# A change to a kernel

A Trainium2 kernel in Tile for eight cores. Each change is traced through the code before it is run; then its result is given, and at the end why.

## The reference

~~~python
import numpy as np
import jax
import jax.numpy as jnp
def _softmax(x, axis=-1):
    return jax.nn.softmax(x, axis=axis)
def _gelu(x):
    return jax.nn.gelu(x, approximate=True)
def _silu(x):
    return jax.nn.silu(x)
def _sigmoid(x):
    return jax.nn.sigmoid(x)
def _layernorm(x, axis=-1, eps=1e-05):
    m = jnp.mean(x, axis=axis, keepdims=True)
    v = jnp.var(x, axis=axis, keepdims=True)
    return (x - m) / jnp.sqrt(v + eps)
def _scatter_add(tgt, idx, src, axis=0):
    return tgt.at[idx].add(src)
def _segment_sum(src, seg, n):
    return jax.ops.segment_sum(src, seg, n)
kernel_name = 'mk_rec_standalone_d1_rec_r8_607844'
def setup_float32(seed: int=0):
    np.random.seed(seed)
    _w = jnp.asarray
    def _rec_inputs():
        import jax
        import jax.numpy as jnp
        _rk = jax.random.key(0)
        r_feature_emb = -0.000292821 + 1.00034 * jax.random.normal(jax.random.fold_in(_rk, 1), (2048, 32, 64), jnp.float32)
        return r_feature_emb
    r_feature_emb = _rec_inputs()
    def _L0_rec_setup():
        import jax, jax.numpy as jnp
        import numpy as np
        NUM_FIELDS = 32
        EMBED_DIM = 64
        INTERACT_DIM = NUM_FIELDS * (NUM_FIELDS - 1) // 2
        key = jax.random.key(0)
        k1, k2 = jax.random.split(key)
        feature_emb = jax.random.normal(k1, (256, NUM_FIELDS, EMBED_DIM), dtype=jnp.float32)
        std = float(np.sqrt(2.0 / (EMBED_DIM + EMBED_DIM)))
        bilinear_W = jax.random.normal(k2, (INTERACT_DIM, EMBED_DIM, EMBED_DIM), dtype=jnp.float32) * std
        return {'feature_emb': feature_emb, 'bilinear_W': bilinear_W}
    _L0_rec_all = _L0_rec_setup()
    _L0_rec_in = {k: v for k, v in _L0_rec_all.items() if k in ('bilinear_W',)}
    del _L0_rec_all
    return {'r_feature_emb': r_feature_emb, 'L0_rec_bilinear_W': _L0_rec_in['bilinear_W']}
def reference_float32(r_feature_emb, L0_rec_bilinear_W):
    import jax
    import jax.numpy as jnp
    def _L0_rec_ref(feature_emb, bilinear_W):
        import jax, jax.numpy as jnp
        import numpy as np
        NUM_FIELDS = 32
        EMBED_DIM = 64
        INTERACT_DIM = NUM_FIELDS * (NUM_FIELDS - 1) // 2
        nf = feature_emb.shape[1]
        i_idx, j_idx = jnp.triu_indices(nf, k=1)
        v_i = feature_emb[:, i_idx, :]
        v_j = feature_emb[:, j_idx, :]
        proj = jnp.einsum('bpd,pde->bpe', v_i, bilinear_W)
        return proj * v_j
    y = _L0_rec_ref(r_feature_emb, L0_rec_bilinear_W)
    return y
_drawn_inputs = setup_float32
def setup_float32(seed=0):
    import zlib
    import numpy as np
    out = dict(_drawn_inputs(seed))
    spreads = {}
    factors = {}
    for name, (base, spread) in spreads.items():
        noise = np.random.default_rng([zlib.crc32(name.encode()), seed]).standard_normal(out[name].shape)
        drawn = base * np.exp(spread * noise) if base else spread * noise
        out[name] = jnp.asarray(drawn.astype(out[name].dtype))
    for name, factor in factors.items():
        out[name] = (out[name] * factor).astype(out[name].dtype)
    return out
def setup_inputs():
    return {k: jnp.asarray(v).astype(jnp.bfloat16) for k, v in setup_float32(0).items()}
def reference(**inputs):
    out = reference_float32(**{k: v.astype(jnp.float32) for k, v in inputs.items()})
    return jax.tree.map(lambda v: v.astype(jnp.bfloat16), out)
~~~

## The kernel

This version passes the check below.

~~~python
from concourse import mybir
from concourse.libnrt import PhysicalAddress, get_dma_mask_from_physical, logical_to_physical_core_id
from concourse.masks import make_identity
NF, D = 32, 64
OFF = [sum(NF - 1 - k for k in range(i)) for i in range(NF)]
NP = NF * (NF - 1) // 2
NQ = NF // 2
T = 2
RP = 8
NB = 8
NEAR = 4
UNITS = [(0, 4, 0, 1), (0, 4, 1, 1), (4, 4, 0, 1), (4, 4, 1, 1)] + [(p, 8, 0, 2) for p in range(8, NP, 8)]
FIRST_STORES = [
    [],
    [],
    [],
    [(0, 0, 1), (1, 0, 1), (2, 0, 0)],
    [(0, 1, 4), (4, 0, 1, 0), (1, 1, 4), (0, 4, 8), (2, 1, 4), (4, 0, 1, 1), (3, 1, 4), (1, 4, 8)],
    [(2, 4, 8), (3, 4, 8), (5, 0, 1), (4, 1, 4)],
    [(5, 1, 4), (4, 4, 8), (6, 0, 4), (5, 4, 8)],
    [(7, 0, 4), (6, 4, 8), (7, 4, 8)],
    [(8, 0, 4), (8, 4, 8)],
]
AHEAD = 4
INFLIGHT = 4
SIGNAL = 2
FORWARDER = 1
GROUPS = [[q] for q in range(1, 11)] + [list(range(11, NQ))]
BF = mybir.dt.bfloat16
F32 = mybir.dt.float32
def input_shard_spec():
    return {"r_feature_emb": (("core_b", "core_a", "hbm"), None, None)}
def segments(p0, p1):
    segs = []
    for i in range(NF - 1):
        a, b = max(p0, OFF[i]), min(p1, OFF[i] + NF - 1 - i)
        if a < b:
            segs.append((i, i + 1 + a - OFF[i], a, b))
    return segs
def kernel(tc, ins, outs):
    nc = tc.nc
    x, w, out = ins["r_feature_emb"], ins["L0_rec_bilinear_W"], outs[0]
    width = [NF - 1 - 2 * q for q in range(NQ)]
    wbase = [0, 0] + [sum(width[1:q]) for q in range(2, NQ)]
    unit_of = [min(u for u, (p0, n, _, _) in enumerate(UNITS) if p0 + n > OFF[2 * q]) for q in range(NQ)]
    last = len(UNITS) - 1
    load_at = [3] + [unit_of[g[0]] - AHEAD for g in GROUPS]
    forward_at = [5] + [unit_of[g[0]] - AHEAD + 1 for g in GROUPS]
    done_at = [at + 2 for at in forward_at]
    order = mybir.DependencyInfo(mybir.DependencyClass.NoSync, mybir.DependencyReason.SCHED_ONLY)
    sync = mybir.DependencyInfo(mybir.DependencyClass.Sync, mybir.DependencyReason.DATA)
    with (
        tc.sbuf_pool(name="const", bufs=1) as const,
        tc.psum_pool(name="ps", bufs=5) as ps,
        tc.psum_pool(name="pst", bufs=2) as pst,
    ):
        ident = const.tile([128, 128], BF, name="ident")
        warm = const.tile([128, 1], BF, name="warm")
        v = const.tile([128, T, NF, D], BF, name="v")
        vt = const.tile([128, NQ, T, 128], BF, name="vt")
        w0 = const.tile([128, width[0], D], BF, name="w0")
        w1 = const.tile([128, width[0], D], BF, name="w1")
        wt = const.tile([128, sum(width[1:]), D], BF, name="wt")
        twin = const.tile([128, T, 8 * T * RP * D], BF, name="twin")
        recv = [
            twin[:, k - 2] if k in (2, 3) else const.tile([128, 8 * T * RP * D], BF, name=f"recv{k}")[:]
            for k in range(NB)
        ]
        def weights(i, c, n):
            q, h = i // 2, 64 * (i % 2)
            return ((w0, w1)[i] if q == 0 else wt)[h:h + 64, wbase[q] + c:wbase[q] + c + n, :]
        def wload(eng, i, c, n):
            p = min(OFF[i], NP - 1) + c
            return eng.dma_start(out=weights(i, c, n), in_=w[p:p + n].rearrange("p d e -> d p e"))
        def xload(eng, f0, f1, t0=0, t1=T):
            return eng.dma_start(
                out=v[:, t0:t1, f0:f1, :],
                in_=x[128 * t0:128 * t1, f0:f1, :].rearrange("(t p) f d -> p t f d", p=128),
            )
        def group(f):
            if f == 0:
                return w1[64:128]
            c, n = wbase[GROUPS[f - 1][0]], sum(width[q] for q in GROUPS[f - 1])
            return wt[:, c:c + n, :]
        def transposes(q, copy, t0=0, t1=T, behind=None):
            pt = pst.tile([128, T, 128], BF, name="pt")
            for t in range(t0, t1):
                flip = nc.tensor.transpose(
                    pt[:, t], v[:, t, 2 * q:2 * q + 2, :].rearrange("p f d -> p (f d)"), ident[:]
                )
                if behind is not None:
                    tc.add_manual_dep(flip.ins, behind.ins.name, order, reason="after the earlier units")
            copy(out=vt[:, q, t0:t1], in_=pt[:, t0:t1])
        make_identity(nc, ident[:])
        nc.scalar.copy(out=warm[:], in_=ident[:, 0:1])
        xload(nc.sync, 0, 5)
        wload(nc.sync, 0, 0, 8)
        xload(nc.sync, 5, 17)
        wload(nc.sync, 0, 8, 8)
        xload(nc.sync, 17, 25)
        transposes(0, nc.vector.tensor_copy, 0, 1)
        transposes(0, nc.scalar.copy, 1, 2)
        muls = []
        with tc.collective(
            replica_groups=[list(range(8))],
            sems=2 * NB + INFLIGHT + 6,
            shared_outs=recv + [wt[:], w1[64:128]],
        ) as cc:
            arrivals, credit = cc.sems[:NB], cc.sems[NB:2 * NB]
            sent = cc.sems[2 * NB:2 * NB + INFLIGHT]
            wsem, wsent, told = cc.sems[-6:-2], cc.sems[-2], cc.sems[-1]
            def view(u):
                _, n, _, nt = UNITS[u]
                return recv[u % NB][:, :8 * nt * n * D].rearrange("p (s t f) -> p s t f", s=8, t=nt)
            def store(u, s0, s1, half=None):
                p0, n, t0, nt = UNITS[u]
                if nt == T:
                    to = out[256 * s0:256 * s1, p0:p0 + n, :].rearrange("(s p) q e -> p s (q e)", p=128)
                    of = view(u)[:, s0:s1].rearrange("p s t f -> p (s t) f")
                else:
                    to = out[:, p0:p0 + n, :].rearrange("(s t p) q e -> p s t (q e)", t=T, p=128)[:, s0:s1, t0]
                    of = view(u)[:, s0:s1, 0]
                if s1 == 0:
                    to = out[0:256, p0:p0 + n, :].rearrange("(t p) q e -> p t (q e)", p=128)
                    of = twin[:, :, 0:n * D]
                if half is not None:
                    to, of = to[:, half:half + 1], of[:, half:half + 1]
                nc.sync.dma_start(out=to, in_=of)
            for u, (p0, n, t0, nt) in enumerate(UNITS):
                k, slot, first = u % NB, view(u), None
                for q in range(1, NQ):
                    if max(4, unit_of[q] - 2) == u:
                        transposes(q, nc.scalar.copy, behind=mm)
                for t in range(t0, t0 + nt):
                    for i, j, a, b in segments(p0, p0 + n):
                        acc = ps.tile([128, RP * D], F32, name="acc")
                        mm = nc.tensor.matmul(
                            acc[:, :(b - a) * D],
                            lhsT=vt[64 * (i % 2):64 * (i % 2) + 64, i // 2, t],
                            rhs=weights(i, a - OFF[i], b - a).rearrange("p q e -> p (q e)"),
                            start=True, stop=True,
                        )
                        mul = nc.vector.tensor_mul(
                            slot[:, 0, t - t0, (a - p0) * D:(b - p0) * D],
                            acc[:, :(b - a) * D],
                            v[:, t, j:j + b - a, :].rearrange("p f d -> p (f d)"),
                        )
                        first = first or mul
                muls.append(mul)
                for arm in tc.SwitchCoreId([mybir.EngineType.Pool, mybir.EngineType.SP], n=128):
                    rank, base = arm.logical % 8, arm.logical - arm.logical % 8
                    late = []
                    if u == (1 if rank else 0):
                        late.append((wload(nc.sync, 0, 16, 15), mul))
                    if u == (4 if rank else 0):
                        late.append((xload(nc.sync, 25, 32), first))
                    for load, behind in late if rank else ():
                        tc.add_manual_dep(load.ins, behind.ins.name, sync, reason="behind the first results")
                    if rank == 0:
                        if u >= NB:
                            cc.remote_sem_update_broadcast(credit[k], release=[slot[:, 1:8]], local_sem=told)
                            cc.wait_inc(credit[k], SIGNAL, acquire_for_writing=[warm[:]])
                        for f, at in enumerate(forward_at):
                            if at == u:
                                cc.wait_inc(wsem[f % 4], 8, acquire=[group(f)])
                        if u < len(FIRST_STORES):
                            for e, s0, s1, *half in FIRST_STORES[u]:
                                if 1 < s1 <= NEAR:
                                    cc.wait_inc(arrivals[e % NB], 8 * (NEAR - 1), acquire=[view(e)[:, 1:NEAR]])
                                elif s1 == 8:
                                    cc.wait_inc(credit[e % NB], 8 * (8 - NEAR), acquire=[view(e)[:, NEAR:8]])
                                store(e, s0, s1, *half)
                        else:
                            cc.wait_inc(arrivals[k], 8 * 7, acquire=[slot[:, 1:8]])
                            store(u, 0, 8)
                        if u == last:
                            cc.wait_inc(
                                told, (last + 1 - NB) * nc.gpsimd.remote_dma_broadcast_local_sem_inc,
                                block_collective=True, acquire_for_writing=[warm[:]],
                            )
                        continue
                    pa = PhysicalAddress.from_phys(logical_to_physical_core_id(base, arm.node_id_4))
                    reach = get_dma_mask_from_physical(arm.pa.phys, pa.phys)
                    shard = 4 * (rank >> 1 & 1) + 2 * (rank >> 2) + (rank & 1)
                    mask = 0x00ff if reach == 0xffff else reach
                    assert reach & mask == mask and mask.bit_count() == 8
                    here = dict(pid=pa.pnc, routing_id=pa.rid, dma_engine_mask=mask)
                    for f, at in enumerate(load_at):
                        if at == u:
                            pieces = (
                                [(1, 0, 16), (1, 16, 15)] if f == 0
                                else [(i, 0, width[i // 2]) for q in GROUPS[f - 1] for i in (2 * q, 2 * q + 1)]
                            )
                            for piece in pieces:
                                load = wload(nc.sync, *piece)
                                tc.add_manual_dep(load.ins, muls[u].ins.name, sync, reason="pace the loads")
                    if u >= NB:
                        cc.wait_inc(credit[k], SIGNAL, block_collective=True)
                    if u >= INFLIGHT:
                        cc.wait_inc(
                            sent[u % INFLIGHT], 8, block_collective=True,
                            acquire_for_writing=[view(u - INFLIGHT)[:, 0]],
                        )
                    cc.remote_dma(
                        slot[:, shard], slot[:, 0], local_sem=sent[u % INFLIGHT],
                        remote_sem=(arrivals if u >= len(FIRST_STORES) or shard < NEAR else credit)[k], **here,
                    )
                    for f in range(len(forward_at)) if rank == FORWARDER else ():
                        if done_at[f] == u:
                            cc.wait_inc(wsent, 8, block_collective=True, acquire_for_writing=[group(f)])
                    for f in range(len(forward_at)) if rank == FORWARDER else ():
                        if forward_at[f] == u:
                            cc.remote_dma(group(f), group(f), remote_sem=wsem[f % 4], local_sem=wsent, **here)
                    if u == last:
                        for e in range(u - INFLIGHT + 1, u + 1):
                            cc.wait_inc(
                                sent[e % INFLIGHT], 8, block_collective=True,
                                acquire_for_writing=[view(e)[:, 0]],
                            )
            nc.sync.clobber_nop(
                [nc.sync.lower_ap(t) for t in [r for k, r in enumerate(recv) if k != last % NB] + [warm[:], wt[:], w1[64:128]]]
            )
            nc.sync.keepalive_nop([nc.sync.lower_ap(recv[last % NB])])
~~~

## The check

Each version is built for the chip and then run in the instruction-level simulator with its race detector on. The run must end, and the outputs must be finite and agree with the reference within bounds. A version can fail by a data race, a semaphore race, a deadlock, NaN or inf, wrong values, a read of memory that it has not written, or a refusal by the build. The simulator fills memory that was never written with NaN and refuses most reads of bytes that still belong to an earlier tile. Tile gives a tile its slot at its first write; tiles of one tag take their slots in the order in which the code first writes them, while other ready work may be reordered; a deadlock over slots is found when the kernel is built. The race detector takes semaphore waits and drains, with what follows from them, as order. Queue order serves between TensorE's matmuls and transposes, except in the row-tile case below; on another engine it does not order a compute instruction's write after an earlier compute instruction's read, whatever the distance. It also counts as data races, when nothing orders them, two engines on one PSUM bank and 32-partition quadrant, reads included; two matmuls from different row tiles of one tiling mode into one bank and quadrant; and two Pool instructions in which different Q7 cores both read or both write the same 16 partitions, the cores being counted from each operand's start partition. A wait on an engine's compute instruction covers its earlier compute instructions. Most reads of SBUF or PSUM bytes last written under another tensor's name are refused, padding included.

## Change 1, to the kernel above

~~~diff
--- before.py
+++ after.py
@@ -100,7 +100,7 @@
         xload(nc.sync, 17, 25)
         transposes(0, nc.vector.tensor_copy, 0, 1)
         transposes(0, nc.scalar.copy, 1, 2)
-        muls = []
+        muls, puts = [], []
         with tc.collective(
             replica_groups=[list(range(8))],
             sems=2 * NB + INFLIGHT + 6,
@@ -125,7 +125,10 @@
                     of = twin[:, :, 0:n * D]
                 if half is not None:
                     to, of = to[:, half:half + 1], of[:, half:half + 1]
-                nc.sync.dma_start(out=to, in_=of)
+                put = nc.sync.dma_start(out=to, in_=of)
+                for before in puts[-1:]:
+                    tc.add_manual_dep(put.ins, before.ins.name, order, reason="as listed")
+                puts.append(put)
             for u, (p0, n, t0, nt) in enumerate(UNITS):
                 k, slot, first = u % NB, view(u), None
                 for q in range(1, NQ):
@@ -156,6 +159,7 @@
                         late.append((xload(nc.sync, 25, 32), first))
                     for load, behind in late if rank else ():
                         tc.add_manual_dep(load.ins, behind.ins.name, sync, reason="behind the first results")
+                    puts.clear()
                     if rank == 0:
                         if u >= NB:
                             cc.remote_sem_update_broadcast(credit[k], release=[slot[:, 1:8]], local_sem=told)
~~~

### Trace

1. Hunks in order.
 - Hunk 1: `muls = []` becomes `muls, puts = [], []`; a Python list, no memory touched.
 - Hunk 2: in `store`, the DMA's handle is kept as `put`; `for before in puts[-1:]` adds a manual edge of kind `order` (NoSync, SCHED_ONLY) from the previous listed store; then `puts.append(put)`. Queue touched: SP. No buffer, semaphore, shape or index changes.
 - Hunk 3: `puts.clear()` inside each `SwitchCoreId` arm, before `if rank == 0`.

2. Hunk 1: is `muls` still right? `muls.append(mul)` and `muls[u].ins.name` see the same list. `puts` is bound before `store` is called, and `store` only reads and appends to it, so no local-name error. Closed.

3. Hunk 2, direction of the edge. The passing call `tc.add_manual_dep(flip.ins, behind.ins.name, order, ...)` puts the flip after `behind`. The new call `add_manual_dep(put.ins, before.ins.name, order, ...)` therefore puts the new store after the older one. `dma_start` returns an object with `.ins`, as `load.ins` of `wload` shows. Both ends are `nc.sync` DMAs, so a NoSync edge has one issuing queue to be realised on.

4. Can an edge cross arms? Without the clear, the first store of one arm would be tied to the last store of another core's arm. `puts.clear()` runs at the top of every arm, before any `store`, so `puts[-1:]` is empty for the first store of that arm. Trips:
 - u=0..2: lists empty, no edge.
 - u=3, a rank-0 arm: (0,0,1), then (1,0,1) after it, then (2,0,0) after that: two edges. The next rank-0 arm starts empty again.
 - u=4: eight stores, seven edges.
 - u=5: four stores, three edges; u=8: two stores, one edge.
 - u=9 to `last`: one `store(u, 0, 8)` per arm, no edge.
 Arms with rank 1 to 7 call no `store`. No edge leaves its arm or its unit.

5. Does an edge close a cycle in the scheduler? Every edge runs from an earlier traced store to a later one. The waits, `cc.wait_inc(arrivals[...])` and `cc.wait_inc(credit[...])`, are traced before the store that reads their acquired view. Data edges run forward also. All edges agree with program order, so the graph stays acyclic.

6. Does the stricter queue create a hang between cores? At u=4 the own-data store (4,0,1,0) now sits behind (0,1,4), (1,1,4) and (0,4,8), hence behind foreign arrivals of units 0 and 1. Do those senders need anything from that store? Senders of units 0 to 7 skip `if u >= NB`, so no credit is needed; they wait on their own `sent` and on weights from their own loads and the forwarder. Rank 0 gives nothing to them there.
 First credit: at u=8, `remote_sem_update_broadcast(credit[0], release=[slot[:, 1:8]])` needs the reads of unit 0's foreign slices, issued at u=4. The stores (8,0,4) and (8,4,8), which need unit 8's sends, are traced after that release in the same arm. At u=9 the release of slot 1 needs (1,1,4) and (1,4,8), both at u=4. Slot 7's release at u=15 needs (7,4,8) of u=7. No release waits on a store that waits on that release. Closed by the release standing ahead of the stores.

7. Slot reuse by own results: the muls of u=8 overwrite `slot[:, 0]` of slot 0, read by (0,0,1) at u=3 and, as unit 0's slices 1 to 3, by (0,1,4) at u=4; slot 4 is overwritten at u=12, after reads in u=4 and u=5. The delayed stores remain earlier in trace, so the wait is forward only. `twin[:, :, 0:n * D]` in (2,0,0) holds units 2 and 3 at n=4: 256 elements per half, written by the muls of u=2 and u=3 before the store. Unchanged.

8. Is a needed wait lost? The Trainium skill's DMA page says that completion on one issuing engine is not FIFO, so a NoSync edge must not stand in for a data wait. Here consecutive stores only read SBUF and write disjoint blocks of `out`: different `p0`, rows or halves ((4,0,1,0) and (4,0,1,1) take separate 128-row pieces). No store reads another's output. The acquires and releases are untouched, so no semaphore gains or loses an increment.

9. Weighing. No operand, space or semaphore count changes. The riskiest place is the in-order chain at u=4, where an own-data store stands behind foreign arrivals; it closes because `if u >= NB` exempts those senders from credit and every release precedes its dependents. How the builder realises a NoSync edge inside an arm is not printed, a small residual doubt. The forecast is a pass.

Verdict before the run: it passes the check (chance of passing: 91 in 100).

### Result

The version passed the check.

## Why change 1 passed

A near version deadlocked:

~~~text
concourse.bass_interp.DeadlockException: Deadlock detected!
Core 0, ins I-631, BassTileSwitchBlock from kernel.py::153 deadlocked waiting for instruction I-646, InstDMACopy from kernel.py::128 to start in instruction I-631
Core 0, ins I-631, BassTileSwitchBlock from kernel.py::153 deadlocked waiting for instruction I-772, InstDMACopy from kernel.py::128 to start in instruction I-631
Core 0, ins I-631, BassTileSwitchBlock from kernel.py::153 deadlocked waiting for i
~~~

From that version to this one:

~~~diff
--- before.py
+++ after.py
@@ -160,4 +160,5 @@
                     for load, behind in late if rank else ():
                         tc.add_manual_dep(load.ins, behind.ins.name, sync, reason="behind the first results")
+                    puts.clear()
                     if rank == 0:
                         if u >= NB:
~~~

The place where this change could most easily have broken is the list shared by all arms. `for arm in tc.SwitchCoreId(..., n=128)` traces every arm in one Python loop, and 16 of the 128 logical ids have `rank == 0` and list stores. A core runs only its own arm.

`puts.clear()` runs at the head of each arm, ahead of `if rank == 0`. So `puts[-1:]` is empty at an arm's first `store`, and each edge joins two stores that the same core issues, in the order listed.

The near version lacks only that line. There the first store of a later rank-0 arm, or of a later unit, takes an edge from the last store of an earlier arm. The message names core 0's `BassTileSwitchBlock` I-631 "waiting for instruction I-646, InstDMACopy ... to start in instruction I-631", and then I-772: a switch block waiting for stores inside itself. Likely these are stores of different rank-0 arms, of which core 0 executes one; the message does not give the arms.

The deciding rule rests on the one-line difference: an edge must not join stores of two arms of one switch block. The message shows only a block that waits for its own contents; it does not say that they lie in an arm which core 0 does not run.

Within an arm the edges follow program order, and the own-slice stores that stand behind foreign ones at u=4 to u=6 wait for arrivals that need no credit, since `if u >= NB` exempts them.

On a chip. No chip run of this version is shown, and a pass in the simulator leaves that open.

The trace in hindsight. The forecast was right. Step 4 decided it: it names the missing clear as the cross-arm tie.

Step 6 is false on "sits behind (0,1,4), (1,1,4) and (0,4,8)": (4,0,1,0) is second, behind (0,1,4) alone; (4,0,1,1) follows those three. Also false is "needs (1,1,4) and (1,4,8)": unit 9's `slot[:, 1:8]` starts at element 1024, unit 1's slices are 256 elements, so only slices 4 to 7, read by (1,4,8), lie under that release. The same error stands in "needs the reads of unit 0's foreign slices" at u=8: only slices 4 to 7, read by (0,4,8), lie under that release. Also false is that the senders wait on weights from "the forwarder": `here` addresses rank 0 alone and only rank 0 waits on `wsem`, so the other senders use their own loads.

Step 7 is false on "after reads in u=4 and u=5": unit 4's own slice is read at u=4 only; its slot's last read is (4,4,8) at u=6.

The result shows that the NoSync edges inside an arm do no harm in the simulator; how the builder realises them, step 9's doubt, is still not printed.

To carry over. When a change chains instructions through a Python list inside a `SwitchCoreId` loop, check that the list is emptied per arm, so that no edge joins two arms of one switch block. Then check that edges inside an arm agree with its waits and releases.
